# Filler matmuls on TensorE during its idle stretches in a graph-attention layernorm kernel

A Trainium2 kernel in raw Bass, reviewed for correctness before it was run.

## The reference

~~~python
import numpy as np
import jax
import jax.numpy as jnp
def _softmax(x, axis=-1):
    return jax.nn.softmax(x, axis=axis)
def _gelu(x):
    return jax.nn.gelu(x, approximate=True)
def _silu(x):
    return jax.nn.silu(x)
def _sigmoid(x):
    return jax.nn.sigmoid(x)
def _layernorm(x, axis=-1, eps=1e-05):
    m = jnp.mean(x, axis=axis, keepdims=True)
    v = jnp.var(x, axis=axis, keepdims=True)
    return (x - m) / jnp.sqrt(v + eps)
def _scatter_add(tgt, idx, src, axis=0):
    return tgt.at[idx].add(src)
def _segment_sum(src, seg, n):
    return jax.ops.segment_sum(src, seg, n)
kernel_name = 'mk_adj_resnorm_d1_adj_r2_5f6a17'
def setup_inputs(seed: int=0):
    np.random.seed(seed)
    _w = jnp.asarray
    def _rec_inputs():
        import jax
        import jax.numpy as jnp
        _gk = jax.random.key(seed)
        x = -9.806e-05 + 1 * jax.random.normal(jax.random.fold_in(_gk, 1), (2048, 128), jnp.float32)
        _a = jax.random.bernoulli(jax.random.fold_in(_gk, 2), 0.00195312, (2048, 2048))
        _a = jnp.logical_or(_a, jnp.swapaxes(_a, -1, -2))
        _a = jnp.logical_or(_a, jnp.eye(2048, dtype=bool))
        _af = _a.astype(jnp.float32)
        _af = _af * jax.random.uniform(jax.random.fold_in(_gk, 3), (2048, 2048), jnp.float32, 0.05, 1)
        adj = _af
        return (x, adj)
    x, adj = _rec_inputs()
    def _L0_gnn_setup():
        import jax, jax.numpy as jnp
        import numpy as np
        N_NODE = 2048
        N_FEA_IN = 128
        N_FEA_OUT = 128
        key = jax.random.key(seed)
        k_x, k_a, k_w, k_att = jax.random.split(key, 4)
        stdv_w = 1.0 / np.sqrt(N_FEA_OUT)
        stdv_a = 1.0 / np.sqrt(2 * N_FEA_OUT)
        X = jax.random.normal(k_x, (N_NODE, N_FEA_IN), dtype=jnp.float32)
        A = jax.random.uniform(k_a, (N_NODE, N_NODE), dtype=jnp.float32)
        W = jax.random.uniform(k_w, (N_FEA_IN, N_FEA_OUT), minval=-stdv_w, maxval=stdv_w, dtype=jnp.float32)
        a = jax.random.uniform(k_att, (1, 2 * N_FEA_OUT), minval=-stdv_a, maxval=stdv_a, dtype=jnp.float32)
        return {'X': X, 'A': A, 'W': W, 'a': a}
    _L0_gnn_all = _L0_gnn_setup()
    _L0_gnn_in = {k: v for k, v in _L0_gnn_all.items() if k in ('W', 'a')}
    del _L0_gnn_all
    return {'x': x, 'adj': adj, 'L0_gnn_W': _L0_gnn_in['W'], 'L0_gnn_a': _L0_gnn_in['a']}
def reference(x, adj, L0_gnn_W, L0_gnn_a):
    import jax
    import jax.numpy as jnp
    def _L0_gnn_ref(X, A, W, a):
        import jax, jax.numpy as jnp
        import numpy as np
        N_NODE = 2048
        N_FEA_IN = 128
        N_FEA_OUT = 128
        XW = jnp.matmul(X, W)
        f = W.shape[1]
        s_col = jnp.matmul(XW, a[0, :f])
        s_row = jnp.matmul(XW, a[0, f:])
        Z1 = jax.nn.leaky_relu(s_row[:, None] + s_col[None, :], negative_slope=0.01)
        den = jnp.exp(Z1)
        num = jnp.matmul(A, den)
        att = jnp.where(num != 0, den / jnp.where(num != 0, num, 1.0), 0.0)
        H = jnp.matmul(A, jnp.matmul(att, XW))
        return H
    x = _layernorm(x + _L0_gnn_ref(x, adj, L0_gnn_W, L0_gnn_a), axis=-1)
    return x
_drawn_inputs = setup_inputs
def setup_inputs(seed=0):
    import zlib
    import numpy as np
    out = dict(_drawn_inputs(seed))
    spreads = {}
    factors = {}
    for name, (base, spread) in spreads.items():
        noise = np.random.default_rng([zlib.crc32(name.encode()), seed]).standard_normal(out[name].shape)
        drawn = base * np.exp(spread * noise) if base else spread * noise
        out[name] = jnp.asarray(drawn.astype(out[name].dtype))
    for name, factor in factors.items():
        out[name] = (out[name] * factor).astype(out[name].dtype)
    return out
~~~

## The kernel before

This version passed the check below.

Parts that the change does not touch are left out, as marked.

~~~python
import concourse.bass as bass
from concourse import mybir
from contextlib import ExitStack
import numpy as np
P = 128
W = 512
FEAT = 128
SLOPE = 0.01
EPS = 1e-5
NONE = 30000.0
TINY = 1e-18
NODES = 2048
NB = NODES // P
NS = 2 * NB - 1
BATCH = ((0, 8), (8, 16), (16, 20), (20, 24), (24, 28), (28, NS))
EARLY = 3
LOGS_AT = {0: 3, 4: 4, 8: 5}
EXPS_AT = {1: 3, 5: 4, 9: 5}
LOWS_AT = {2: 3, 6: 4, 10: 5}
CROW = 8
WEIGHTS = {n: (2 * (n - 10), 2 * (n - 10) + 1) for n in range(10, NB)}
AHEAD = 3
LRING = 3
LAG = 2
XG = 4
SUMS_AT = tuple((0,) if t == 0 else (1, 2) if t == 1 else (t + 1,) if t < NB - 1 else () for t in range(NB))
R = 128
R2 = 96
DSCALE = 8 * float(np.log(2.0))
# ... lines 30 to 38 left out
def graph_attention_layernorm(nc, xT, x, adjT, w, wT, a2, cst, before, ids, out):
# ... lines 40 to 44 left out
    ALU = mybir.AluOpType
    ACT = mybir.ActivationFunctionType
    AX = mybir.AxisListType
    N = NODES
    NC = N // W
    H = N // 2
    NG = 3
    ctx = ExitStack()
    with ctx:
        def sb(name, shape, dt=F32):
            return ctx.enter_context(nc.sbuf_tensor(name, shape, dt))
        def sem(name):
            return ctx.enter_context(nc.semaphore(name))
        def dram(name, shape, dt=F32):
            return nc.dram_tensor(name, shape, dt, kind="Internal").ap()
        A = sb("A", [P, 2, NB, 2, H], F16)
# ... lines 61 to 63 left out
        D = sb("D", [P, 2, NS, P], F16)
# ... lines 65 to 67 left out
        wgt = sb("wgt", [P, N], F16)
        sums = sb("sums", [P, N], F16)
        E = sb("E", [P, NB, R], F16)
        c99 = sb("c99", [P, NB])
# ... lines 72 to 91 left out
        sortw = spare[:, NB * NB:2 * NB * NB]
        place = sortw[:, 0:2 * NB].rearrange("p (i b) -> p i b", i=2)
        grp = sortw[:, 2 * NB:3 * NB]
        eexp = sortw[:, 3 * NB:5 * NB].rearrange("p (i b) -> p i b", i=2)
        rank = sortw[:, 5 * NB:7 * NB].rearrange("p (i b) -> p i b", i=2)
        ccol = sortw[:, 7 * NB:8 * NB]
        rcol = sortw[:, 8 * NB:9 * NB]
        steps = spare[:, 512:512 + 2 * NS].rearrange("p (i s) -> p i s", i=2)
        t16 = spare[:, 576:576 + 4 * NB].rearrange("p (i b) -> p i b", i=4)
        stats = spare[:, 640:640 + 6 * NB].rearrange("p (b v) -> p b v", v=6)
        wbias = spare[:, 832:832 + NB]
        mv = spare[:, 768:768 + 2 * NB].rearrange("p (b v) -> p b v", v=2)
        xTs = tmp
        wTs = stage[:, N:N + FEAT]
        ws = stage[:, N + FEAT:N + 2 * FEAT]
        wa = stage[:, N + 2 * FEAT:N + 4 * FEAT].rearrange("p (i q) -> p i q", i=2)
        vals = xws[:, 0:5 * NB].bitcast(BF16).rearrange("p (i b v) -> p i b v", i=2, v=5)
        tri = xws[:, 640:640 + P]
        idt = xws[:, 768:768 + 2 * NB].rearrange("p (b v) -> p b v", v=2)
        less = xws[:, 800:864].bitcast(BF16)
        ones16 = xws[:, 864:928].bitcast(BF16)
        where = xws[:, 928:928 + NB]
        above = xws[:, 944:944 + NB]
        top = xws[:, 960:961]
        left = xws[:, 968:968 + NB]
        rowtop = xws[0:1, 384:384 + P]
        counted = [stage[:, i * H:(i + 1) * H].bitcast(BF16) for i in range(2)]
        cmp3 = xws[:, 1024:1024 + NB * NB].rearrange("p (j b) -> p j b", j=NB)
        spread = xws[:, 1536:1536 + NB * NB]
        onesr = xws[:, 1792:1792 + P]
        flags = [D[:, :, :, :].rearrange("p a s j -> p (a s j)")[:, i * N:(i + 1) * N].bitcast(BF16) for i in range(3)]
        lowhot = flags[0].rearrange("p (b j) -> p b j", b=NB)
        hot = flags[2][:, 0:NB * NB]
        hot3 = hot.rearrange("p (m j) -> p m j", m=NB)
        highhot = flags[2][:, NB * NB:2 * NB * NB].rearrange("p (b h) -> p b h", b=NB)
        moved = flags[1][:, 0:NB * 5 * NB].rearrange("p (b v h) -> p b v h", b=NB, v=5)
        ramp16 = wgt
        raw_late = [A[:, 1, b, :, :].rearrange("p a i -> p (a i)").bitcast(F32) for b in range(NB)]
        raw = raw_late + raw_late[1:] + [spare[:, :]]
        e01 = crow
        lz = [tmp[:, 0:H], tmp[:, H:N]]
        wx = stage[0:R, 0:N]
        L_t = [stage[:, i * H:(i + 1) * H] for i in range(LRING)]
        BT = rrow
        Bn = crow
        Bs = xws
        B16 = D[:, :, 0:NB, :]
        HT = rrow
        xs = stage[:, 0:N]
        y = crow[:, :].rearrange("p (b f) -> p b f", b=NB)
        d_xw = dram("d_xw", [N, FEAT])
        d_b = dram("d_b", [N, FEAT])
        ps = ctx.enter_context(nc.psum_tensor("ps", [P, 8, W], F32))
        num = [ps[:, c, :] for c in range(NC)]
        num2 = [ps[:, 2 * i:2 * i + 2, :].rearrange("p c w -> p (c w)") for i in range(2)]
        sum_bank = [2, 3, 6, 7]
        bt = [ps[:, NC + c, :] for c in range(NC)]
        names = """in_w in_x0 in_x1 in_x2 in_x3 in_ws in_c p_wa wa_sb p_row p_col r_even r_odd rcol_sb ccol_sb p_xw xw_sb xw_out
            const ramp flags flags_used flags_sum vals_r vals_c pv where hots p_place perm_r perm_c rs_ready cs_ready thr hot p_pre top p_top rowtop cmax crow_t crow_sb
            slots_ready mask_ready hi_done hi_dve lo_dve e_zero e_hi e_ready p_sums sums_hi sums_sb
            m_ready e_exp v d_z d_lz d_exp d_lo e01_ready bias_ready w_exp w_hi w_lo num_ready
            lz_ready sq_done ln_done sub_done exp_done att_ready bt_added bt_sb b_t b_sb bt0_sb b_t0 b0_sb b_out
            b_in0 b_in1 bhi_done blo_done ht ht_sb h_t x_in var std y_ready stored""".split()
        names += [f"g{i}" for i in range(NB)] + [f"xws_in{i}" for i in range(NB // XG)]
        S = {n: sem(n) for n in names}
        block = ctx.enter_context(nc.Block())
        def wait_lo(engine, n):
            engine.wait_ge(S["lo_dve"], n + 1)
        def low_part(engine, n):
            h, b = divmod(n, NB)
            return engine.tensor_tensor(A[:, h, b, 1, :], raw[n], A[:, h, b, 0, :], ALU.subtract)
        def batch(i):
            s0, s1 = BATCH[i]
            z = zlate[:, 0:(s1 - s0) * P] if i >= 2 else tmp[:, i * H:(i + 1) * H]
            return (z, [D[:, d, s0:s1, :].rearrange("p s j -> p (s j)") for d in range(2)], s1)
        @block.sync
        def _(sp):
            sp.dma_start(wTs[:, :], wT).then_inc(S["in_w"], 16)
            sp.dma_start(a2s[:, :], a2).then_inc(S["in_w"], 16)
            for c in range(NC):
                sp.dma_start(xTs[:, c * W:(c + 1) * W], xT[:, c * W:(c + 1) * W]).then_inc(S[f"in_x{c}"], 16)
            sp.dma_start(ws[:, :], w).then_inc(S["in_ws"], 16)
            sp.dma_start(tri[:, :], before).then_inc(S["in_c"], 16)
            sp.dma_start(idt[:, :, :], ids).then_inc(S["in_c"], 16)
            sp.dma_start(cstt[:, :], cst).then_inc(S["in_c"], 16)
            sp.wait_ge(S["xw_sb"], 1)
            sp.dma_start(d_xw.rearrange("(b p) f -> p b f", p=P), stage[:, 0:N].rearrange("p (b f) -> p b f", b=NB)
                         ).then_inc(S["xw_out"], 16)
            sp.wait_ge(S["bt_added"], NB * NC)
            sp.dma_start(xs.rearrange("p (b f) -> p b f", b=NB), x.rearrange("(b p) f -> p b f", p=P)).then_inc(S["x_in"], 16)
            sp.wait_ge(S["b_out"], 16 * NB)
            for g in range(2):
                sp.dma_start(Bs[:, g * N // 2:(g + 1) * N // 2].rearrange("p (b f) -> p b f", b=NB // 2),
                             d_b.rearrange("(b p) f -> p b f", p=P)[:, g * NB // 2:(g + 1) * NB // 2, :]).then_inc(S[f"b_in{g}"], 16)
            for c in range(NC):
                sp.wait_ge(S["y_ready"], c + 1)
                sp.dma_start(out.rearrange("(b p) f -> p b f", p=P)[:, 4 * c:4 * c + 4, :],
                             y[:, 4 * c:4 * c + 4, :]).then_inc(S["stored"], 16)
            sp.wait_ge(S["stored"], 16 * NC)
        @block.gpsimd
        def _(pool):
            nc.gpsimd.memset(ident[:, :], 1.0).then_inc(S["const"], 1)
            nc.gpsimd.memset(epst[:, 0:1], EPS).then_inc(S["const"], 1)
            nc.gpsimd.memset(epst[:, 1:2], TINY).then_inc(S["const"], 1)
            nc.gpsimd.memset(E[:, :, :], 0.0).then_inc(S["e_zero"], 1)
            pool.wait_ge(S["const"], 3)
            nc.gpsimd.affine_select(out=ident[:, :], in_=ident[:, :], compare_op=ALU.is_equal, fill=0.0, base=0,
                                    pattern=[[-1, P]], channel_multiplier=1).then_inc(S["const"], 1)
            nc.gpsimd.iota(ramp16[:, :], pattern=[[1, N]], base=0, channel_multiplier=0,
                           allow_small_or_imprecise_dtypes=True).then_inc(S["ramp"], 1)
            nc.gpsimd.memset(onesb[:, :], 1.0).then_inc(S["const"], 1)
            nc.gpsimd.memset(ones16[:, :], 1.0).then_inc(S["pv"], 1)
            nc.gpsimd.memset(onesr[:, :], 1.0).then_inc(S["pv"], 1)
            pool.wait_ge(S["in_c"], 48)
            nc.gpsimd.tensor_scalar(less[:, :], tri[:, :], 1.0, None, ALU.subtract).then_inc(S["pv"], 1)
            nc.gpsimd.tensor_scalar(where, idt[:, :, 0], float(P), None, ALU.mult).then_inc(S["pv"], 1)
            pool.wait_ge(S["pv"], 4)
            nc.gpsimd.tensor_tensor(where, where, idt[:, :, 1], ALU.add).then_inc(S["where"], 1)
            def values(i, col, n, done):
                nc.gpsimd.tensor_copy(vals[:, i, :, 0:2], idt[:, :, :]).then_inc(S["pv"], 1)
                nc.gpsimd.tensor_copy(vals[:, i, :, 2], col[:, :]).then_inc(S["pv"], 1)
                pool.wait_ge(S["pv"], n + 2)
                nc.gpsimd.tensor_tensor(left, col[:, :], vals[:, i, :, 2], ALU.subtract).then_inc(S["pv"], 1)
                pool.wait_ge(S["pv"], n + 3)
                nc.gpsimd.tensor_copy(vals[:, i, :, 3], left).then_inc(S["pv"], 1)
                pool.wait_ge(S["pv"], n + 4)
                nc.gpsimd.tensor_tensor(left, left, vals[:, i, :, 3], ALU.subtract).then_inc(S["pv"], 1)
                pool.wait_ge(S["pv"], n + 5)
                nc.gpsimd.tensor_copy(vals[:, i, :, 4], left).then_inc(S[done], 1)
            pool.wait_ge(S["rcol_sb"], 1)
            values(0, rcol, 4, "vals_r")
            pool.wait_ge(S["ccol_sb"], 1)
            pool.wait_ge(S["vals_r"], 1)
            values(1, ccol, 9, "vals_c")
            pool.wait_ge(S["perm_r"], 1)
            rows = adjT.rearrange("k (h i) -> (k h) i", h=2)
            def fetch(n):
                h, b = divmod(n, NB)
                if NB <= n < 2 * NB - 1:
                    wait_lo(pool, b + 1)
                nc.gpsimd.indirect_dma_start(
                    out=raw[n], out_offset=None, in_=rows,
                    in_offset=bass.IndirectOffsetOnAxis(ap=perm[:, 0, h, b:b + 1], axis=0)).then_inc(S[f"g{b}"], 16)
            for n in range(NB):
                fetch(n)
            pool.wait_ge(S["perm_c"], 1)
            pool.wait_ge(S["xw_out"], 16)
            for b in range(NB):
                if b == NB - 1:
                    pool.wait_ge(S["w_exp"], NB)
                    pool.wait_ge(S["slots_ready"], 1)
                fetch(NB + b)
                nc.gpsimd.indirect_dma_start(
                    out=xws[:, b * FEAT:(b + 1) * FEAT], out_offset=None, in_=d_xw,
                    in_offset=bass.IndirectOffsetOnAxis(ap=perm[:, 1, 2, b:b + 1], axis=0)).then_inc(S[f"xws_in{b // XG}"], 16)
            for b in range(NB):
                if b == 0:
                    pool.wait_ge(S["b0_sb"], 1)
                if b >= NB // 2 and b % 4 == 0:
                    pool.wait_ge(S["b_sb"], b // 4 - 1)
                nc.gpsimd.indirect_dma_start(
                    out=d_b, out_offset=bass.IndirectOffsetOnAxis(ap=ranku[:, b:b + 1], axis=0),
                    in_=Bn[:, b * FEAT:(b + 1) * FEAT], in_offset=None).then_inc(S["b_out"], 16)
        def transpose_back(pe, c):
            pe.wait_ge(S["ht_sb"], c + 1)
            for b in range(4 * c, 4 * c + 4):
                mm = nc.tensor.transpose(num[c][:, (b % 4) * P:(b % 4 + 1) * P], HT[:, b * P:(b + 1) * P], ident[:, :])
            mm.then_inc(S["h_t"], 1)
        @block.tensor
        def _(pe):
            pe.wait_ge(S["in_w"], 32)
            nc.tensor.matmul(bt[0][:, 0:2], wTs[:, :], a2s[:, :], start=True, stop=True).then_inc(S["p_wa"], 1)
            pe.wait_ge(S["wa_sb"], 1)
            pe.wait_ge(S["const"], 4)
            def rows_of(c):
                pe.wait_ge(S[f"in_x{c}"], 16)
                nc.tensor.matmul(num[c], wa[:, 1, :], xTs[:, c * W:(c + 1) * W], start=True, stop=True).then_inc(S["p_row"], 1)
            def columns_of_r():
                for b in range(NB):
                    if b % 4 == 0:
                        h, c = divmod(b // 4, 2)
                        pe.wait_ge(S["r_odd"] if c else S["r_even"], h + 1)
                    mm = nc.tensor.transpose(bt[3][:, 32 * b:32 * b + 32], rrow[0:32, b * P:(b + 1) * P], ident[0:32, 0:32])
                mm.then_inc(S["p_col"], 1)
            def column_of_c(b):
                return nc.tensor.matmul(bt[2][:, b:b + 1], xTs[:, b * P:(b + 1) * P], wa[:, 0, 0:1], start=True, stop=True)
            def rows_of_xw(b):
                return nc.tensor.matmul(num[b // 4][:, (b % 4) * P:(b % 4 + 1) * P], xTs[:, b * P:(b + 1) * P], ws[:, :],
                                        start=True, stop=True)
            for c in range(NC):
                rows_of(c)
            columns_of_r()
            pe.wait_ge(S["const"], 5)
            pe.wait_ge(S["in_ws"], 16)
            for b in range(NB):
                fl = flags[b % 3]
                pe.wait_ge(S["flags"], b + 1)
                for kb in range(b, NB):
                    mm = nc.tensor.matmul(bt[0][:, kb:kb + 1], fl[:, kb * P:(kb + 1) * P], onesb[:, :],
                                          start=(b == 0 and kb == 0), stop=(b == NB - 1), skip_group_check=True)
                mm.then_inc(S["flags_used"], 1)
                for k in range(2 * (b % 8), 2 * (b % 8) + 2):
                    mm = column_of_c(k) if b < 8 else rows_of_xw(k)
                if b == 7:
                    mm.then_inc(S["p_col"], 1)
            mm.then_inc(S["p_xw"], 1)
            def place_sorted(i):
                pe.wait_ge(S["hots"], i + 1)
                for b in range(NB):
                    mm = nc.tensor.matmul(bt[1][:, 0:5 * NB], lowhot[:, b, :], moved[:, b, :, :].rearrange("p v h -> p (v h)"),
                                          start=(b == 0), stop=(b == NB - 1))
                mm.then_inc(S["p_place"], 1)
            pe.wait_ge(S["top"], 1)
            nc.tensor.transpose(bt[3][0:1, 0:P], top, ident[:, :]).then_inc(S["p_top"], 1)
            pe.wait_ge(S["rowtop"], 1)
            pe.wait_ge(S["pv"], 4)
            nc.tensor.matmul(bt[2][:, NB * NB:NB * NB + 1], onesr[0:1, :], rowtop[0:1, 0:1], start=True, stop=True).then_inc(S["cmax"], 1)
            place_sorted(0)
            pe.wait_ge(S["rs_ready"], 1)
            nc.tensor.matmul(bt[0][:, 0:NB], onesr[0:1, :], rs[0:1, :], start=True, stop=True).then_inc(S["thr"], 1)
            pe.wait_ge(S["hot"], 1)
            nc.tensor.matmul(bt[2][:, 0:NB * NB], less[:, :], hot[:, :], start=True, stop=True)
            nc.tensor.matmul(bt[3][:, 0:NB * NB], ones16[:, :], hot[:, :], start=True, stop=True).then_inc(S["p_pre"], 1)
            place_sorted(1)
            pe.wait_ge(S["cs_ready"], 1)
            for b in range(NB):
                mm = nc.tensor.matmul(bt[b // 4][:, (b % 4) * P:(b % 4 + 1) * P], cs[:, b:b + 1].to_broadcast([P, P]),
                                      ident[:, :], start=True, stop=True)
            mm.then_inc(S["crow_t"], 1)
            pe.wait_ge(S["e_hi"], 6)
            pe.wait_ge(S["e_ready"], 1)
            pe.wait_ge(S["xw_sb"], 1)
            def add_sums(n):
                h, b = divmod(n, NB)
                wait_lo(pe, n)
                for c in range(2):
                    bank = sum_bank[2 * h + c]
                    nc.tensor.matmul(ps[0:R, bank, :], E[:, b, :], A[:, h, b, 0, c * W:(c + 1) * W],
                                     start=(b == 0), stop=False, skip_group_check=True)
                    mm = nc.tensor.matmul(ps[0:R2, bank, :], E[:, b, 0:R2], A[:, h, b, 1, c * W:(c + 1) * W],
                                          start=False, stop=(b == NB - 1), skip_group_check=True)
                if b == NB - 1:
                    mm.then_inc(S["p_sums"], 1)
            for n in range(NB):
                add_sums(n)
            pe.wait_ge(S["crow_sb"], 1)
            pe.wait_ge(S["w_lo"], 1)
            pe.wait_ge(S["d_lo"], 2)
            HW = W // 2
            def add_num(t):
                h, J = divmod(t, NB)
                bank = 2 * (t % 2)
                lo = pe.value_load(lohi[0:1, 0, J:J + 1], min_val=0, max_val=NB - 1)
                hi1 = pe.value_load(lohi[0:1, 1, J:J + 1], min_val=1, max_val=NB)
                if J == 0:
                    pe.wait_ge(S["sums_sb"], 2 * h + 2)
                if h == 0 and J % 4 == 1:
                    pe.wait_ge(S["d_lo"], 3 + J // 4)
                if t >= 2:
                    pe.wait_ge(S["att_ready"], t - 1)
                for c in range(2):
                    o = h * H + c * W
                    nc.tensor.matmul(num[bank + c][:, 0:HW], wgt[0:R, J * P:(J + 1) * P], sums[0:R, o:o + HW],
                                     start=True, stop=False, skip_group_check=True)
                with pe.Fori(lo, hi1) as k:
                    slot = J + (NB - 1) - k
                    for d, a in ((0, 0), (0, 1), (1, 0)):
                        for c in range(2):
                            nc.tensor.matmul(num[bank + c], D[:, d, bass.ds(slot, 1), :], A[:, h, bass.ds(k, 1), a, c * W:(c + 1) * W],
                                             start=False, stop=False, skip_group_check=True)
                for c in range(2):
                    o = h * H + c * W + HW
                    mm = nc.tensor.matmul(num[bank + c][:, HW:W], wgt[0:R, J * P:(J + 1) * P], sums[0:R, o:o + HW],
                                          start=False, stop=True, skip_group_check=True)
                mm.then_inc(S["num_ready"], 1)
            def add_bt(t):
                h, J = divmod(t, NB)
                if h == 0 and J % XG == 0:
                    pe.wait_ge(S[f"xws_in{J // XG}"], 16 * XG)
                pe.wait_ge(S["att_ready"], t + 1)
                for c in range(2):
                    nc.tensor.matmul(bt[2 * h + c], xws[:, J * FEAT:(J + 1) * FEAT], L_t[t % LRING][:, c * W:(c + 1) * W],
                                     start=(J == 0), stop=(J == NB - 1)).then_inc(S["bt_added"], 1)
            def transpose_b(c, to):
                for b in range(4 * c, 4 * c + 4):
                    mm = nc.tensor.transpose(ps[:, to, (b % 4) * P:(b % 4 + 1) * P], BT[:, b * P:(b + 1) * P], ident[:, :])
                return mm
            for t in range(2 * NB):
                add_num(t)
                if t < NB:
                    for b in SUMS_AT[t]:
                        add_sums(NB + b)
                if t >= LAG:
                    add_bt(t - LAG)
                if t == NB + LAG + 1:
                    pe.wait_ge(S["bt0_sb"], 1)
                    transpose_b(0, NC)
                    transpose_b(1, NC + 1).then_inc(S["b_t0"], 1)
            for t in range(2 * NB - LAG, 2 * NB):
                add_bt(t)
            for c in (2, 3):
                pe.wait_ge(S["bt_sb"], c - 1)
                transpose_b(c, c - 2).then_inc(S["b_t"], 1)
            for c in range(NC):
                for k in range(NB):
                    if c == 0 and k % (NB // 2) == 0:
                        pe.wait_ge(S["blo_done"], k // (NB // 2) + 1)
                    for i, (d, a) in enumerate(((0, 0), (0, 1), (1, 0))):
                        mm = nc.tensor.matmul(bt[c], B16[:, d, k, :], A[:, c // 2, k, a, c % 2 * W:(c % 2 + 1) * W],
                                              start=(k == 0 and i == 0), stop=(k == NB - 1 and i == 2))
                mm.then_inc(S["ht"], 1)
                if c:
                    transpose_back(pe, c - 1)
            transpose_back(pe, NC - 1)
        @block.scalar
        def _(act):
            nc.scalar.preload_act_table_set("natural_log_exp_and_others")
            for c in (0, 2):
                act.wait_ge(S["p_row"], c + 1)
                nc.scalar.copy(rrow[:, c * W:(c + 1) * W], num[c]).then_inc(S["r_even"], 1)
            for b in range(NB):
                act.wait_ge(S["flags"], b + 1)
                if b >= 2:
                    act.wait_ge(S["flags_sum"], b - 1)
                nc.scalar.activation(counted[b % 2][:, b * P:N], flags[b % 3][:, b * P:N], ACT.Copy, accum_out=above[:, b:b + 1]
                                     ).then_inc(S["flags_sum"], 1)
            act.wait_ge(S["p_xw"], 1)
            act.wait_ge(S["flags_sum"], NB)
            nc.scalar.copy(stage[:, 0:N], ps[:, 0:4, :].rearrange("p c w -> p (c w)")).then_inc(S["xw_sb"], 1)
            act.wait_ge(S["m_ready"], 1)
            nc.scalar.activation(eexp[:, 0, :], rs[:, :], ACT.Exp, bias=sc[:, 0:1]).then_inc(S["e_exp"], 1)
            nc.scalar.activation(eexp[:, 1, :], rs[:, :], ACT.Exp, bias=sc[:, 1:2], scale=SLOPE).then_inc(S["e_exp"], 1)
            act.wait_ge(S["e_zero"], 1)
            Ef = E[:, :, :].rearrange("p b r -> p (b r)")
            for g in range(3):
                for br in range(2):
                    o = 32 * g + NB * br
                    nc.scalar.activation(Ef[:, o:o + (R + 1) * (NB - 1) + 1:R + 1], rs[:, :], ACT.Exp, bias=sc[:, br:br + 1],
                                         scale=SLOPE if br else 1.0).then_inc(S["e_hi"], 1)
            def weights(J):
                nc.scalar.activation(wx[:, J * P:(J + 1) * P], crow[0:R, J * P:(J + 1) * P], ACT.Exp, bias=wbias[0:R, J:J + 1],
                                     scale=cstt[0:R, 0:1]).then_inc(S["w_exp"], 1)
            for n in range(NB):
                act.wait_ge(S[f"g{n}"], 16)
                nc.scalar.copy(A[:, 0, n, 0, :], raw[n]).then_inc(S["hi_done"], 1)
                if n == CROW:
                    act.wait_ge(S["crow_t"], 1)
                    nc.scalar.copy(crow[:, :], ps[:, 4:8, :].rearrange("p c w -> p (c w)")).then_inc(S["crow_sb"], 1)
                if n in WEIGHTS:
                    act.wait_ge(S["crow_sb"], 1)
                    act.wait_ge(S["xw_out"], 16)
                    act.wait_ge(S["mask_ready"], 1)
                    for J in WEIGHTS[n]:
                        weights(J)
            act.wait_ge(S["slots_ready"], 1)
            jc = nc.values_load_multi_w_load_instructions(
                jk[0:1, :], engines=[mybir.EngineType.Activation], min_val=0, max_val=(NB - 1) * P,
                skip_runtime_bounds_check_because="a multiple of 128 below N")[1]
            def den_logs(i):
                z, _, s1 = batch(i)
                if i > 2:
# ... lines 453 to 470 left out
            def split_sums(c):
                act.wait_ge(S["p_sums"], c // 2 + 1)
                nc.scalar.copy(sums[0:R, c * W:(c + 1) * W], ps[0:R, sum_bank[c], :]).then_inc(S["sums_hi"], 1)
            def leaky_row(t):
                h, J = divmod(t, NB)
# ... lines 476 to 482 left out
            den_exps(2)
            act.wait_ge(S["d_lo"], 2)
            act.wait_ge(S["bias_ready"], 2)
            leaky_row(0)
            act.wait_ge(S["w_lo"], 1)
            for t in range(2 * NB):
                h, J = divmod(t, NB)
                L = L_t[t % LRING]
                act.wait_ge(S["num_ready"], t + 1)
                if t >= LRING:
                    act.wait_ge(S["bt_added"], 2 * (t - LRING + 1))
                nc.scalar.activation(L, num2[t % 2], ACT.Square, scale=1.0 / 256).then_inc(S["sq_done"], 1)
                act.wait_ge(S["sq_done"], t + 1)
                nc.scalar.activation(L, L, ACT.Ln, bias=epst[:, 1:2]).then_inc(S["ln_done"], 1)
                if t == NB + LAG + 2:
                    act.wait_ge(S["b_t0"], 1)
                    nc.scalar.activation(Bn[:, 0:H], ps[:, NC:NC + 2, :].rearrange("p c w -> p (c w)"), ACT.Identity).then_inc(S["b0_sb"], 1)
                if t + 1 < 2 * NB:
                    leaky_row(t + 1)
                act.wait_ge(S["sub_done"], t + 1)
                nc.scalar.activation(L, L, ACT.Exp, bias=ebias[:, J:J + 1]).then_inc(S["exp_done"], 1)
                if t in LOGS_AT:
                    den_logs(LOGS_AT[t])
                if t in EXPS_AT:
                    den_exps(EXPS_AT[t])
                if t in (NB - 4, NB - 3):
                    g = t - (NB - 4)
                    act.wait_ge(S["d_z"], NS)
                    nc.scalar.activation(e01[:, g * H:(g + 1) * H], rrow[:, g * H:(g + 1) * H], ACT.Exp, bias=sc[:, 1:2], scale=SLOPE
                                         ).then_inc(S["e01_ready"], 1)
                if t == NB - 2:
                    for c in (2, 3):
                        split_sums(c)
            def b_out(c):
                act.wait_ge(S["b_t"], c - 1)
                nc.scalar.activation(Bn[:, c * W:(c + 1) * W], num[c - 2], ACT.Identity).then_inc(S["b_sb"], 1)
            for c in (2, 3):
                b_out(c)
            for g in range(2):
                act.wait_ge(S[f"b_in{g}"], 16)
                nc.scalar.copy(B16[:, 0, g * NB // 2:(g + 1) * NB // 2, :].rearrange("p b f -> p (b f)"),
                               Bs[:, g * N // 2:(g + 1) * N // 2]).then_inc(S["bhi_done"], 1)
            for c in range(NC):
                act.wait_ge(S["ht"], c + 1)
                nc.scalar.copy(HT[:, c * W:(c + 1) * W], bt[c]).then_inc(S["ht_sb"], 1)
            for c in range(NC):
                act.wait_ge(S["var"], c + 1)
                nc.scalar.activation(rstd[:, 4 * c:4 * c + 4], mv[:, 4 * c:4 * c + 4, 1], ACT.Sqrt, bias=epst[:, 0:1]
                                     ).then_inc(S["std"], 1)
        @block.vector
        def _(dve):
            chain = [0]
            def link(ins):
                chain[0] += 1
                ins.then_inc(S["v"], 1)
                dve.wait_ge(S["v"], chain[0])
            V = nc.vector
            dve.wait_ge(S["p_wa"], 1)
            V.tensor_copy(wa[:, :, :], bt[0][:, 0:2].unsqueeze(2).to_broadcast([P, 2, P])).then_inc(S["wa_sb"], 1)
            for c in (1, 3):
                dve.wait_ge(S["p_row"], c + 1)
                V.tensor_copy(rrow[:, c * W:(c + 1) * W], num[c]).then_inc(S["r_odd"], 1)
            def rank_step(b):
                if b >= 3:
                    dve.wait_ge(S["flags_used"], b - 2)
                    dve.wait_ge(S["flags_sum"], b - 2)
                fl = flags[b % 3]
                v = rcol[:, b:b + 1]
                m = (b + 1) * P
                if m < N:
                    V.tensor_scalar(fl[:, m:N], rrow[:, m:N], v, None, ALU.is_gt)
                V.scalar_tensor_tensor(fl[:, b * P:m], rrow[:, b * P:m], v, tri[:, :], ALU.is_gt, ALU.mult
                                       ).then_inc(S["flags"], 1)
            def mark_places(i, at):
                link(V.tensor_scalar(split[:, 1, :], at, P - 1, None, ALU.bitwise_and))
                link(V.tensor_scalar(split[:, 0, :], at, 7, None, ALU.logical_shift_right))
                link(V.tensor_copy(place[:, :, :], split[:, :, :]))
                link(V.tensor_tensor(highhot, place[:, 0, :].unsqueeze(2).to_broadcast([P, NB, NB]),
                                     ramp16[:, 0:NB].unsqueeze(1).to_broadcast([P, NB, NB]), ALU.is_equal))
                dve.wait_ge(S["vals_c" if i else "vals_r"], 1)
                V.tensor_tensor(moved, highhot.unsqueeze(2).to_broadcast([P, NB, 5, NB]),
                                vals[:, i, :, :].unsqueeze(3).to_broadcast([P, NB, 5, NB]), ALU.mult)
                for b in range(NB):
                    op = V.tensor_scalar(lowhot[:, b, :], ramp16[:, 0:P], place[:, 1, b:b + 1], None, ALU.is_equal)
                op.then_inc(S["hots"], 1)
            def fetch_places(i, out_col, done, ready):
                dve.wait_ge(S["p_place"], i + 1)
                s5 = bt[1][:, 0:5 * NB].rearrange("p (v b) -> p v b", v=5)
                link(V.tensor_copy(rest2[:, :], s5[:, 1, :]))
                link(V.scalar_tensor_tensor(rest[:, :], s5[:, 0, :], float(P), rest2[:, :], ALU.mult, ALU.add))
                V.tensor_scalar(perm[:, i, 0, :], rest[:, :], 2.0, None, ALU.mult)
                V.tensor_scalar(perm[:, i, 1, :], rest[:, :], 2.0, 1.0, ALU.mult, ALU.add)
                V.tensor_copy(perm[:, i, 2, :], rest[:, :]).then_inc(S[done], 1)
                link(V.tensor_copy(rest2[:, :], s5[:, 4, :]))
                link(V.tensor_tensor(rest2[:, :], s5[:, 3, :], rest2[:, :], ALU.add))
                V.tensor_tensor(out_col[:, :], s5[:, 2, :], rest2[:, :], ALU.add).then_inc(S[ready], 1)
                dve.wait_ge(S[ready], 1)
            dve.wait_ge(S["p_col"], 1)
            V.tensor_copy(rcol[:, :], bt[3][:, 0:W:W // NB]).then_inc(S["rcol_sb"], 1)
            dve.wait_ge(S["rcol_sb"], 1)
            dve.wait_ge(S["r_even"], 2)
            dve.wait_ge(S["r_odd"], 2)
            dve.wait_ge(S["in_c"], 48)
            for b in range(NB):
                rank_step(b)
            dve.wait_ge(S["p_col"], 2)
            V.tensor_copy(ccol[:, :], bt[2][:, 0:NB]).then_inc(S["ccol_sb"], 1)
            dve.wait_ge(S["ccol_sb"], 1)
            V.tensor_reduce(top, ccol[:, :], AX.X, ALU.max).then_inc(S["top"], 1)
            dve.wait_ge(S["flags_sum"], NB)
            dve.wait_ge(S["where"], 1)
            link(V.tensor_tensor(rest[:, :], where, above, ALU.add))
            dve.wait_ge(S["flags_used"], NB)
            dve.wait_ge(S["ramp"], 1)
            link(V.tensor_tensor(ranku[:, :], rest[:, :], bt[0][:, 0:NB], ALU.subtract))
# ... lines 598 to 711 left out
            def split_sums(c):
                dve.wait_ge(S["sums_hi"], c + 1)
                V.tensor_tensor(sums[32:64, c * W:(c + 1) * W], ps[32:64, sum_bank[c], :], sums[32:64, c * W:(c + 1) * W],
                                ALU.subtract).then_inc(S["sums_sb"], 1)
            for c in range(2):
# ... lines 717 to 721 left out
            for t in range(2 * NB):
                h, J = divmod(t, NB)
                L = L_t[t % LRING]
# ... lines 725 to 733 left out
                if t == NB + LAG:
                    dve.wait_ge(S["bt_added"], 2 * NB)
                    dve.wait_ge(S["e01_ready"], 2)
                    V.tensor_tensor(BT[:, 0:H], ps[:, NC:NC + 2, :].rearrange("p c w -> p (c w)"), e01[:, 0:H], ALU.mult
                                    ).then_inc(S["bt0_sb"], 1)
                if t in LOWS_AT:
# ... lines 740 to 753 left out
            dve.wait_ge(S["x_in"], 16)
            dve.wait_ge(S["b_out"], 16 * NB)
            for c in range(NC):
                dve.wait_ge(S["h_t"], c + 1)
# ... lines 758 to 771 left out
def kernel(x, adj, L0_gnn_W, L0_gnn_a):
# ... lines 773 to 788 left out
    args = [nc.dram_tensor(n, v.shape, mybir.dt.from_np(v.dtype), kind="ExternalInput").ap() for n, v in arrays.items()]
    args.append(nc.dram_tensor("out", x.shape, mybir.dt.float32, kind="ExternalOutput").ap())
# ... lines 791 to 794 left out
~~~

## The change

TensorE drops to half clock after a few microseconds of idling, and this kernel leaves it idle at the start, during the sort and during the final permutation of B through DRAM. The change adds a helper, `keep_warm`, that issues throwaway matmuls from the `sums` buffer into PSUM columns holding nothing live, so that the real matmuls afterwards start at full clock. VectorE zeroes the part of `sums` that the filler reads, and waits on `warm_sb`, `xw_sb` and `b_out` place the first, fourth and last bursts. No result of a filler matmul is consumed.

~~~diff
--- before.py
+++ after.py
@@ -145,9 +145,9 @@
         num = [ps[:, c, :] for c in range(NC)]
         num2 = [ps[:, 2 * i:2 * i + 2, :].rearrange("p c w -> p (c w)") for i in range(2)]
         sum_bank = [2, 3, 6, 7]
         bt = [ps[:, NC + c, :] for c in range(NC)]
-        names = """in_w in_x0 in_x1 in_x2 in_x3 in_ws in_c p_wa wa_sb p_row p_col r_even r_odd rcol_sb ccol_sb p_xw xw_sb xw_out
+        names = """warm_sb in_w in_x0 in_x1 in_x2 in_x3 in_ws in_c p_wa wa_sb p_row p_col r_even r_odd rcol_sb ccol_sb p_xw xw_sb xw_out
             const ramp flags flags_used flags_sum vals_r vals_c pv where hots p_place perm_r perm_c rs_ready cs_ready thr hot p_pre top p_top rowtop cmax crow_t crow_sb
             slots_ready mask_ready hi_done hi_dve lo_dve e_zero e_hi e_ready p_sums sums_hi sums_sb
             m_ready e_exp v d_z d_lz d_exp d_lo e01_ready bias_ready w_exp w_hi w_lo num_ready
             lz_ready sq_done ln_done sub_done exp_done att_ready bt_added bt_sb b_t b_sb bt0_sb b_t0 b0_sb b_out
@@ -258,10 +258,16 @@
                 mm = nc.tensor.transpose(num[c][:, (b % 4) * P:(b % 4 + 1) * P], HT[:, b * P:(b + 1) * P], ident[:, :])
             mm.then_inc(S["h_t"], 1)
         @block.tensor
         def _(pe):
+            def keep_warm(count, bank, n=W):
+                for _ in range(count):
+                    nc.tensor.matmul(ps[:, bank, 0:n], sums[:, 0:P], sums[:, 0:n], start=True, stop=True)
+            pe.wait_ge(S["warm_sb"], 1)
+            keep_warm(4, 0)
             pe.wait_ge(S["in_w"], 32)
             nc.tensor.matmul(bt[0][:, 0:2], wTs[:, :], a2s[:, :], start=True, stop=True).then_inc(S["p_wa"], 1)
+            keep_warm(3, 5)
             pe.wait_ge(S["wa_sb"], 1)
             pe.wait_ge(S["const"], 4)
             def rows_of(c):
                 pe.wait_ge(S[f"in_x{c}"], 16)
@@ -305,14 +311,17 @@
             nc.tensor.transpose(bt[3][0:1, 0:P], top, ident[:, :]).then_inc(S["p_top"], 1)
             pe.wait_ge(S["rowtop"], 1)
             pe.wait_ge(S["pv"], 4)
             nc.tensor.matmul(bt[2][:, NB * NB:NB * NB + 1], onesr[0:1, :], rowtop[0:1, 0:1], start=True, stop=True).then_inc(S["cmax"], 1)
+            keep_warm(12, 6, 256)
             place_sorted(0)
             pe.wait_ge(S["rs_ready"], 1)
             nc.tensor.matmul(bt[0][:, 0:NB], onesr[0:1, :], rs[0:1, :], start=True, stop=True).then_inc(S["thr"], 1)
             pe.wait_ge(S["hot"], 1)
             nc.tensor.matmul(bt[2][:, 0:NB * NB], less[:, :], hot[:, :], start=True, stop=True)
             nc.tensor.matmul(bt[3][:, 0:NB * NB], ones16[:, :], hot[:, :], start=True, stop=True).then_inc(S["p_pre"], 1)
+            pe.wait_ge(S["xw_sb"], 1)
+            keep_warm(18, 0)
             place_sorted(1)
             pe.wait_ge(S["cs_ready"], 1)
             for b in range(NB):
                 mm = nc.tensor.matmul(bt[b // 4][:, (b % 4) * P:(b % 4 + 1) * P], cs[:, b:b + 1].to_broadcast([P, P]),
@@ -391,8 +400,10 @@
                 add_bt(t)
             for c in (2, 3):
                 pe.wait_ge(S["bt_sb"], c - 1)
                 transpose_b(c, c - 2).then_inc(S["b_t"], 1)
+            pe.wait_ge(S["b_out"], 16 * (NB - 2))
+            keep_warm(16, 2)
             for c in range(NC):
                 for k in range(NB):
                     if c == 0 and k % (NB // 2) == 0:
                         pe.wait_ge(S["blo_done"], k // (NB // 2) + 1)
@@ -536,8 +547,9 @@
                 chain[0] += 1
                 ins.then_inc(S["v"], 1)
                 dve.wait_ge(S["v"], chain[0])
             V = nc.vector
+            V.memset(sums[:, 0:W], 0.0).then_inc(S["warm_sb"], 1)
             dve.wait_ge(S["p_wa"], 1)
             V.tensor_copy(wa[:, :, :], bt[0][:, 0:2].unsqueeze(2).to_broadcast([P, 2, P])).then_inc(S["wa_sb"], 1)
             for c in (1, 3):
                 dve.wait_ge(S["p_row"], c + 1)
~~~

## The check

The check is the build for the chip, then a run in the instruction-level simulator with its race detector on. The run must end, and the outputs must be finite and agree with the reference within bounds. The ways it can end:

A. it passes
B. a data race: two accesses to the same memory (SBUF, PSUM or DRAM) that nothing orders, a PSUM bank conflict among them
C. a semaphore race: a wait that different increments can meet, or an increment or clear that is not ordered with a wait and can change what the wait sees
D. deadlock or hang: instructions wait on each other for ever, whether the build finds the cycle, the simulator stops, or the run times out
E. NaN or inf turns up in an output or on the way
F. wrong values: finite, but they differ from the reference by more than the check allows
G. a read of memory that was never written or still holds another tile's data, or an access out of bounds
H. the build refuses the kernel: no space, an operand or instruction that the hardware rules do not allow, or a check of the builder such as low-precision accumulation
I. the chip stops the program with an error

## The review, before the run

**Source operand.** `keep_warm` reads `sums[:, 0:P]` and `sums[:, 0:n]`. VectorE writes `sums[:, 0:W]` first, and TensorE waits `warm_sb >= 1`, so nothing uninitialised is read. The next visible writer is ScalarE's `split_sums`, behind `p_sums`. TensorE raises `p_sums` after the first four bursts, so that reuse is ordered. By the last burst, `sums` holds real data on all 128 partitions (`R = 128`). TensorE waited for `sums_sb` at `2 * h + 2` before using it, and fp16 products summed in fp32 stay finite.

**Burst 1, bank 0.** `rows_of(0)` overwrites it on the same engine with `start=True`. No other engine reads the bank earlier. Safe.

**Burst 2, bank 5.** VectorE is reading `bt[0]`, which is bank 4. Bank 5 is next used by `place_sorted(0)`. Safe.

**Burst 3, bank 6, columns 0:256.** `cmax` sits in column 256 of this bank. The filler spares that column, and `start=True` clears written-bits rather than data. The bank itself is shared, though, so a VectorE read of `cmax` during the 12 matmuls would be a bank conflict.

That read is in the omitted lines. ScalarE reads `rs` behind `m_ready` alone, so `m_ready` must follow `fetch_places(0, ...)`. The descending sort also makes `thr[:, 0]` the row maximum, which probably joins `cmax` in `sc`. A read there is behind `p_place >= 1`, which TensorE raises after the burst. This is probably ordered but is not proved by the visible code. The earlier `ccol` read of bank 6 is ordered through `top`.

**Burst 4, bank 0.** ScalarE's copy of `ps[:, 0:4, :]` is covered by `pe.wait_ge(S["xw_sb"], 1)`. That increment depends only on `p_xw` and `flags_sum`, so there is no cycle. Bank 0 is next written by `add_num(0)`.

**Burst 5, bank 2.** The last reader of banks 2 and 3 is tile 31. `add_bt(31)` waits `att_ready >= 32` first. `transpose_b(c, c - 2)` targets banks 0 and 1, which ScalarE's `b_out` reads. Bank 2 is free until `transpose_back(2)`.

**Accumulation groups.** No open group lives in a filler bank. The long flags sum is in bank 4.

**Deadlock.** The 16 scatters need `b0_sb` and `b_sb`, both fed by transposes issued before the new wait. It can always be met.

**Least trust: `pe.wait_ge(S["b_out"], 16 * (NB - 2))`.** GpSimd issues 16 indirect scatters, each with `.then_inc(S["b_out"], 16)`. They run in two groups of four behind `b_sb` and a first group of eight behind `b0_sb`. No scatter waits for another to complete. The total is 256, and the wait is for 224.

The Trainium skill's page "DMA: Bandwidth & Descriptors" says completion is not ordered between DMAs, and that a count shared by DMAs in flight does not identify which one landed. Any 14 scatters, or a mix of partial increments from all 16, can reach 224. Different increments can therefore satisfy this wait.

The rest of the kernel avoids that pattern. `in_w` is awaited at 32 of 32, `in_c` at 48 of 48 and `stored` at its total. The old `b_out` waits use `16 * NB`. `xws_in` is split into groups that are awaited whole, and `in_x0..3`, `b_in0/1` and `g{i}` are split as well. `g{i}` is reused only after the earlier load has been consumed.

The filler needs no data from the scatters, so values would be unaffected. A detector that judges the semaphore rather than the data would still object. Waiting for all 256, or giving the first 14 scatters their own semaphore and awaiting it in full, would remove the ambiguity.

Chances: A 22%, B 11%, C 60%, D 1%, E 1%, F 2%, G 1%, H 1%, I 1%.

Forecast: C

## The result

The version failed with a semaphore race.

~~~text
SemaphoreRace: PE (I-3407) waits for semaphore $180 b_out >= 224, which can be met by Pool (I-285) (incremented it to 16), Pool (I-288) (incremented it to 32), Pool (I-291) (incremented it to 48), Pool (I-294) (incremented it to 64), Pool (I-297) (incremented it to 80), Pool (I-300) (incremented it to 96), Pool (I-303) (incremented it to 112), Pool (I-306) (incremented it to 128), Pool (I-310) (incremented it to 144), Pool (I-313) (incremented it to 160), Pool (I-316) (incremented it to 176), Pool (I-319) (incremented it to 192), Pool (I-323) (incremented it to 208), Pool (I-326) (incremented it to 224) and also by Pool (I-291) (incremented it to 48), Pool (I-294) (incremented it to 64), Pool (I-297) (incremented it to 80), Pool (I-300) (incremented it to 96), Pool (I-303) (incremented it to 112), Pool (I-306) (incremented it to 128), Pool (I-310) (incremented it to 144), Pool (I-313) (incremented it to 160), Pool (I-316) (incremented it to 176), Pool (I-319) (incremented it to 192), Pool (I-323) (incremented it to 208), Pool (I-326) (incremented it to 224), Pool (I-329) (incremented it to 240), Pool (I-332) (incremented it to 256): on hardware the wait may pass after either.
~~~

## The repair

A later version passed the same check. Against the failing version:

~~~diff
--- before.py
+++ after.py
@@ -140,19 +140,19 @@
         xs = stage[:, 0:N]
         y = crow[:, :].rearrange("p (b f) -> p b f", b=NB)
         d_xw = dram("d_xw", [N, FEAT])
         d_b = dram("d_b", [N, FEAT])
         ps = ctx.enter_context(nc.psum_tensor("ps", [P, 8, W], F32))
         num = [ps[:, c, :] for c in range(NC)]
         num2 = [ps[:, 2 * i:2 * i + 2, :].rearrange("p c w -> p (c w)") for i in range(2)]
         sum_bank = [2, 3, 6, 7]
         bt = [ps[:, NC + c, :] for c in range(NC)]
-        names = """warm_sb in_w in_x0 in_x1 in_x2 in_x3 in_ws in_c p_wa wa_sb p_row p_col r_even r_odd rcol_sb ccol_sb p_xw xw_sb xw_out
+        names = """warm_sb b_late in_w in_x0 in_x1 in_x2 in_x3 in_ws in_c p_wa wa_sb p_row p_col r_even r_odd rcol_sb ccol_sb p_xw xw_sb xw_out
             const ramp flags flags_used flags_sum vals_r vals_c pv where hots p_place perm_r perm_c rs_ready cs_ready thr hot p_pre top p_top rowtop cmax crow_t crow_sb
             slots_ready mask_ready hi_done hi_dve lo_dve e_zero e_hi e_ready p_sums sums_hi sums_sb
             m_ready e_exp v d_z d_lz d_exp d_lo e01_ready bias_ready w_exp w_hi w_lo num_ready
             lz_ready sq_done ln_done sub_done exp_done att_ready bt_added bt_sb b_t b_sb bt0_sb b_t0 b0_sb b_out
             b_in0 b_in1 bhi_done blo_done ht ht_sb h_t x_in var std y_ready stored""".split()
         names += [f"g{i}" for i in range(NB)] + [f"xws_in{i}" for i in range(NB // XG)]
         S = {n: sem(n) for n in names}
         block = ctx.enter_context(nc.Block())
         def wait_lo(engine, n):
@@ -173,19 +173,20 @@
             sp.dma_start(ws[:, :], w).then_inc(S["in_ws"], 16)
             sp.dma_start(tri[:, :], before).then_inc(S["in_c"], 16)
             sp.dma_start(idt[:, :, :], ids).then_inc(S["in_c"], 16)
             sp.dma_start(cstt[:, :], cst).then_inc(S["in_c"], 16)
             sp.wait_ge(S["xw_sb"], 1)
             sp.dma_start(d_xw.rearrange("(b p) f -> p b f", p=P), stage[:, 0:N].rearrange("p (b f) -> p b f", b=NB)
                          ).then_inc(S["xw_out"], 16)
             sp.wait_ge(S["bt_added"], NB * NC)
             sp.dma_start(xs.rearrange("p (b f) -> p b f", b=NB), x.rearrange("(b p) f -> p b f", p=P)).then_inc(S["x_in"], 16)
-            sp.wait_ge(S["b_out"], 16 * NB)
+            sp.wait_ge(S["b_out"], 16 * (NB - 2))
+            sp.wait_ge(S["b_late"], 32)
             for g in range(2):
                 sp.dma_start(Bs[:, g * N // 2:(g + 1) * N // 2].rearrange("p (b f) -> p b f", b=NB // 2),
                              d_b.rearrange("(b p) f -> p b f", p=P)[:, g * NB // 2:(g + 1) * NB // 2, :]).then_inc(S[f"b_in{g}"], 16)
             for c in range(NC):
                 sp.wait_ge(S["y_ready"], c + 1)
                 sp.dma_start(out.rearrange("(b p) f -> p b f", p=P)[:, 4 * c:4 * c + 4, :],
                              y[:, 4 * c:4 * c + 4, :]).then_inc(S["stored"], 16)
             sp.wait_ge(S["stored"], 16 * NC)
         @block.gpsimd
@@ -245,19 +246,19 @@
                     out=xws[:, b * FEAT:(b + 1) * FEAT], out_offset=None, in_=d_xw,
                     in_offset=bass.IndirectOffsetOnAxis(ap=perm[:, 1, 2, b:b + 1], axis=0)).then_inc(S[f"xws_in{b // XG}"], 16)
             for b in range(NB):
                 if b == 0:
                     pool.wait_ge(S["b0_sb"], 1)
                 if b >= NB // 2 and b % 4 == 0:
                     pool.wait_ge(S["b_sb"], b // 4 - 1)
                 nc.gpsimd.indirect_dma_start(
                     out=d_b, out_offset=bass.IndirectOffsetOnAxis(ap=ranku[:, b:b + 1], axis=0),
-                    in_=Bn[:, b * FEAT:(b + 1) * FEAT], in_offset=None).then_inc(S["b_out"], 16)
+                    in_=Bn[:, b * FEAT:(b + 1) * FEAT], in_offset=None).then_inc(S["b_out" if b < NB - 2 else "b_late"], 16)
         def transpose_back(pe, c):
             pe.wait_ge(S["ht_sb"], c + 1)
             for b in range(4 * c, 4 * c + 4):
                 mm = nc.tensor.transpose(num[c][:, (b % 4) * P:(b % 4 + 1) * P], HT[:, b * P:(b + 1) * P], ident[:, :])
             mm.then_inc(S["h_t"], 1)
         @block.tensor
         def _(pe):
             def keep_warm(count, bank, n=W):
                 for _ in range(count):
@@ -758,19 +759,20 @@
             for c in (2, 3):
                 dve.wait_ge(S["bt_added"], 2 * (2 * NB - 1) + c - 1)
                 V.tensor_tensor(BT[:, c * W:(c + 1) * W], bt[c], e01[:, c * W:(c + 1) * W], ALU.mult).then_inc(S["bt_sb"], 1)
             for g in range(2):
                 dve.wait_ge(S["bhi_done"], g + 1)
                 gb = slice(g * NB // 2, (g + 1) * NB // 2)
                 V.tensor_tensor(B16[:, 1, gb, :].rearrange("p b f -> p (b f)"), Bs[:, g * N // 2:(g + 1) * N // 2],
                                 B16[:, 0, gb, :].rearrange("p b f -> p (b f)"), ALU.subtract).then_inc(S["blo_done"], 1)
             dve.wait_ge(S["x_in"], 16)
-            dve.wait_ge(S["b_out"], 16 * NB)
+            dve.wait_ge(S["b_out"], 16 * (NB - 2))
+            dve.wait_ge(S["b_late"], 32)
             for c in range(NC):
                 dve.wait_ge(S["h_t"], c + 1)
                 blocks = range(4 * c, 4 * c + 4)
                 yc = y[:, 4 * c:4 * c + 4, :].rearrange("p b f -> p (b f)")
                 link(V.tensor_tensor(yc, xs[:, c * W:(c + 1) * W], num[c], ALU.add))
                 for b in blocks:
                     i = V.bn_stats(stats[:, b, :], y[:, b, :])
                 link(i)
                 for b in blocks:
~~~

## Which parts matter

Each of these was run through the same check:

- only the part of the repair at lines 149 to 149 (from `names = """warm_sb in_w in_x0 in_x1 in_x2 in_x3 in_ws in_c p_wa wa_sb `) of the failing version: failed with a semaphore race, as before
- the repair without its part at lines 182 to 182 (from `sp.wait_ge(S["b_out"], 16 * NB)`) of the failing version: deadlocked ("DeadlockException: Deadlock detected! / simulate(): machine quiescent with 53 timeline(s) still parked — deadlock: /   core 0 I-3424: parked on DeviceAcquire { device: Engine { engine: PE, component: WAIT_STAGE }, role: OTHER, parts: DeviceParts { mask: 65535, mode: 0 } }")
- the repair without its part at lines 254 to 254 (from `in_=Bn[:, b * FEAT:(b + 1) * FEAT], in_offset=None).then_inc(S["b_out"`) of the failing version: failed with a semaphore race ("SemaphoreRace: SP (I-67) waits for semaphore $181 b_out >= 224, which can be met by Pool (I-286) (incremented it to 16), Pool (I-289) (incremented it to 32), Pool (I-292) (incremented it to 48), Pool (I-295) (incremented it to 64), Pool (I-298) (incremented it to 80), Pool (I-301) (incremented it to 96), Pool (I-304) (incremented it to 112), Pool (I-307) (incremented it to 128), Pool (I-311) (incremented it to 144), Pool (I-314) (incremented it to 160), Pool (I-317) (incremented it to 176), Pool (I-320) (incremented it to 192), Pool (I-324) (incremented ")
- the repair without its part at lines 767 to 767 (from `dve.wait_ge(S["b_out"], 16 * NB)`) of the failing version: deadlocked ("DeadlockException: Deadlock detected! / simulate(): machine quiescent with 9 timeline(s) still parked — deadlock: /   core 0 I-4331: parked on SemWait { wait: SyncWait { sync_type: semaphore, id: 190, ant_name: Some("var"), wait_mode: sem_ge_imm, wait_value: Some(1), wait_reg: None }, receive_overhead_ns: 8 }")

## Why

**The fault.** Of the waits that the change adds on TensorE, one is at fault: `pe.wait_ge(S["b_out"], 16 * (NB - 2))`. With `NB = 16` it waits for 224. The semaphore is fed by GpSimd's loop of 16 indirect scatters, each ending in `.then_inc(S["b_out"], 16)`, so its final value is 256. The wait asks for 14 increments of a pool of 16 and does not say which 14.

Nothing makes the scatters complete in order. The loop waits for `b0_sb` at `b == 0` and for `b_sb` at `b == 8` and `b == 12`. Those waits order a scatter after the copy that fills its part of `Bn`, not after an earlier scatter. All 16 can therefore be in flight together.

The tool's message counts this out. Its first set has 14 entries, from Pool (I-285) to Pool (I-326), running 16 to 224: trips 0 to 13. Its second set also has 14 entries, from Pool (I-291) to Pool (I-332): trips 2 to 15, with trips 0 and 1 missing. Either set adds 224, hence "on hardware the wait may pass after either".

The older waits on this semaphore, on SP and VectorE, ask for `16 * NB`. Only all 16 increments reach 256, so those waits have a single meaning. The version before the change had only those and passed.

**The repair.** The line that removes the race is the scatter's new increment, `.then_inc(S["b_out" if b < NB - 2 else "b_late"], 16)`. `b_out` now ends at 224, fed by trips 0 to 13 alone. TensorE's wait, left as it was, now asks for the full total and can be met in one way.

The other lines follow from that one:

- `b_late` in `names` only declares the semaphore. That part alone failed with the same race.
- SP's wait becomes 224 on `b_out` plus 32 on `b_late`. Without this part the run deadlocked. SP stands at a wait for 256 that 224 can never satisfy, ahead of its loads into `Bs`. In the code those loads raise `b_in0` and `b_in1`, which lead to `bhi_done`, `blo_done` and TensorE's final matmuls.
- VectorE's wait is split in the same way. Without this part the run deadlocked, and the instruction the message names was parked on `var` at 1. In code order VectorE stands at its wait for 256 before the loop over `h_t` and the layernorm. No printed line raises `var`, for which ScalarE waits; the layernorm work after VectorE's wait, partly left out, is where it would be raised.

Both deadlocks are a count that never arrives, not a cycle.

With the other parts in place but the scatter line left out, the race came back, this time at SP: `b_out >= 224` against 16 increments. There the ambiguous wait stands ahead of SP's read of `d_b`, though in that variant nothing raises `b_late`, so SP's next wait would have held it before the read.

**Cure or silence.** The repair cures the ambiguity: the wait now names 14 particular scatters, and 32 on `b_late` names the other two. It keeps the filler's early start. Waiting on TensorE for `16 * NB` would be a smaller edit and matches the older waits, but it can start the filler later (not run).

The repair touches none of the filler bursts, `warm_sb` or the choice of banks, and the repaired version passed. They have nothing to do with this failure.

**Not settled.** The evidence does not show why the tool reports these two sets out of the many sets of 14. The repair without the declaration in `names` was not run.

## On a chip

Harm to the results is unlikely: the filler after the wait reads `sums` and writes PSUM bank 2, neither of which the scatters touch, and the code that uses `d_b` waits for the full 256, so what would vary is timing: when the filler starts, and with it the TensorE work behind it. The ambiguity itself is real on a chip, since the Trainium skill's page "DMA: Bandwidth & Descriptors" says that DMAs in flight on one semaphore can fill a count before a given one has landed. The absence of harm rests on reading the code, not on a run.

## The review in hindsight

The review was right in both letter and place. The deciding step was to set the total against the wait, "The total is 256, and the wait is for 224", and then to look for anything ordering the completions: "No scatter waits for another to complete." It also saw that harmless values do not excuse the semaphore: "A detector that judges the semaphore rather than the data would still object."

One of its suggested remedies is in effect the repair that passed, which leaves `b_out` to the first 14 scatters by moving the last two to a new semaphore: "giving the first 14 scatters their own semaphore and awaiting it in full". It did not say that the existing waits for `16 * NB` on SP and VectorE must then change as well. Two runs show that leaving either one deadlocks.

The second risk it named, the burst in bank 6 beside `cmax`, was left as "probably ordered". The passing version keeps that burst unchanged, so the check found no conflict there.

## What to carry to other kernels

When a change adds a wait on an existing DMA semaphore, add up every increment that can have landed or be in flight when the wait is tested, and compare the sum with the new threshold. A threshold below that sum is ambiguous unless something orders the completions, even if the work behind it needs none of the data. Give the DMAs to be awaited their own semaphore and wait for its full total. Then update every older wait that counted on the old total, or it will never be met.
